# A change to a kernel

A Trainium2 kernel in raw Bass. Each change is traced through the code before it is run; then its result is given, and at the end why.

## The inputs

From the reference program:

~~~python
kernel_name = 'mk_decoder_preln_d2_seqx_r8_f08f6e'
~~~

The reference program's inputs, by name, type and shape:

~~~text
x: float32 [8, 128, 128]
ctx_768: float32 [8, 77, 96]
L0_attn_Wq: float32 [128, 1024]
L0_attn_Wkv: float32 [128, 2048]
L0_attn_Wo: float32 [1024, 128]
L0_attn_bo: float32 [128]
L0_attn_rel_emb: float32 [32, 16]
L0_xattn_Wq: float32 [128, 128]
L0_xattn_bq: float32 [128]
L0_xattn_Wk: float32 [96, 128]
L0_xattn_bk: float32 [128]
L0_xattn_Wv: float32 [96, 128]
L0_xattn_bv: float32 [128]
L0_xattn_Wo: float32 [128, 128]
L0_xattn_bo: float32 [128]
L0_ffn_gate_w: float32 [16, 128]
L0_ffn_expert_bias: float32 [16]
L0_ffn_w_gate: float32 [16, 128, 128]
L0_ffn_w_up: float32 [16, 128, 128]
L0_ffn_w_down: float32 [16, 128, 128]
L0_ffn_shared_gate_w: float32 [128, 128]
L0_ffn_shared_up_w: float32 [128, 128]
L0_ffn_shared_down_w: float32 [128, 128]
L1_attn_Wqkv: float32 [128, 384]
L1_attn_bqkv: float32 [384]
L1_attn_Wout: float32 [128, 128]
L1_attn_bout: float32 [128]
L1_attn_gamma: float32 [128]
L1_attn_beta: float32 [128]
L1_attn_W1: float32 [128, 512]
L1_attn_b1: float32 [512]
L1_attn_W2: float32 [512, 128]
L1_attn_b2: float32 [128]
L1_xattn_Wq: float32 [128, 128]
L1_xattn_bq: float32 [128]
L1_xattn_Wk: float32 [96, 128]
L1_xattn_bk: float32 [128]
L1_xattn_Wv: float32 [96, 128]
L1_xattn_bv: float32 [128]
L1_xattn_Wo: float32 [128, 128]
L1_xattn_bo: float32 [128]
L1_ffn_Wg: float32 [128, 8]
L1_ffn_W1: float32 [8, 128, 512]
L1_ffn_b1: float32 [8, 512]
L1_ffn_W2: float32 [8, 512, 128]
L1_ffn_b2: float32 [8, 128]
~~~

## The kernel

This version passes the check below. Parts that the changes do not touch are left out, as marked.

~~~python
from contextlib import ExitStack
import numpy as np
import concourse.bass as bass
from concourse import mybir
F32 = mybir.dt.float32
BF16 = mybir.dt.bfloat16
F32R = mybir.dt.float32r
ALU = mybir.AluOpType
ACT = mybir.ActivationFunctionType
AX = mybir.AxisListType.X
P = 128
B = 8
T = B * P
# ... lines 14 to 19 left out
CKV = 96
# ... lines 21 to 23 left out
FF = 512
# ... lines 25 to 62 left out
    earlier = (np.arange(P)[:, None] < np.arange(P)[None, :]).astype(np.float32)
# ... lines 64 to 79 left out
def keep_busy(pe, bank, tables, count):
    pick, ident_bf = tables[:2]
    for _ in range(count):
        pe.matmul(bank[:, 0:4 * P], ident_bf[0:CKV, :], pick[:, 0:4, :], start=True, stop=True)
def program(nc, a, out, scratch, spread0):
# ... lines 85 to 95 left out
    xn_all = sb("xn_all", [P, B, P])
    xnT_all = sb("xnT_all", [P, T])
    consts = sb("consts", [P, 2 * P + 2 * H + E1 + HG])
    ident = consts[:, 0:P]
# ... lines 100 to 114 left out
    earlier = sb("earlier", [P, P], BF16)
# ... lines 116 to 124 left out
    tables = (pick, ident_bf, earlier, ones, gate_w, ebias, wg, b2, x_done, routing)
# ... lines 126 to 130 left out
    stats_done, mv_done, rstd_done, normed, turn_done, copied = (
# ... lines 132 to 134 left out
    ln = {"stats_done": stats_done, "mv_done": mv_done, "rstd_done": rstd_done, "normed": normed, "turn_done": turn_done,
          "copied": copied, "ld_rest": ld_rest}
    HB = B // 2
# ... lines 138 to 150 left out
    def attention0():
        SC = float(DH0) ** -0.5
        GROUPS = 4 * B
        BLOCK = 4
        TURN, PV, DOWN, ADD, NORM = 2, 3, 4, 5, 6
        HT = HB * P
# ... lines 157 to 161 left out
        LATE = {GROUPS // 2 + NORM: range(0, HB)} | {GROUPS + NORM - 3 + b: range(HB + b, HB + b + 1) for b in range(HB)}
# ... lines 163 to 187 left out
        with ExitStack() as st:
# ... lines 189 to 214 left out
            sbk = ps("score", (P, 2, 512))
            tb = [ps(f"turn{j}", (P, HG, P)) for j in range(2)]
            pvf = ps("pv")
# ... lines 218 to 233 left out
            ln = {n: sem("n1_" + n) for n in ("made", "rstd", "xn")}
# ... lines 235 to 277 left out
            def _(pe):
# ... lines 279 to 297 left out
                def fill(k_):
                    what, j, of = fills[k_]
                    bank = fb[k_ % 2]
# ... lines 301 to 303 left out
                    else:
                        pe.wait_ge(copied, k_ + 1)
                    if what == "x":
                        for b in j:
                            pe.wait_ge(ln["xn"], b + 1)
# ... lines 309 to 317 left out
                    else:
                        half, hg = divmod(of, NG)
                        pe.wait_ge(copied, half + 1)
# ... lines 321 to 332 left out
                for n in range(len(fills_at)):
# ... lines 334 to 359 left out
                    if 0 <= g < GROUPS:
                        pe.wait_ge(S["normed"], g + 1)
# ... lines 362 to 387 left out
            def _(act):
# ... lines 389 to 398 left out
                act.activation(relT[:, :], p_rel, ACT.Copy).then_inc(S["rel_out"], 1)
# ... lines 400 to 407 left out
                def bias_out(hg):
                    act.wait_ge(S["ld_bias0" if hg == 0 else "ld_bias1"], 16 if hg == 0 else 16 * (NG - 1))
                    act.activation(free(bias0[:, HG * hg, :], [[P, 2], [2 * P, 2], [1, P]]),
                                   free(reversed0[:, HG * hg, P - 1:P], [[2 * P, 2], [P, 2], [-1, P]]),
                                   ACT.Copy).then_inc(S["bias_out"], 1)
                def fill_out(k_):
                    what, j, of = fills[k_]
                    bank = fb[k_ % 2]
# ... lines 416 to 418 left out
                    if what == "x":
                        width = P * len(j)
                        act.activation(xnT_all[:, P * j[0]:P * j[0] + width], bank[:, 0:width], ACT.Copy).then_inc(S["xT_out"], 1)
                    else:
                        if of >= 2:
                            act.wait_ge(S["scores_done"], BLOCK * (of - 1))
                        act.activation((q if what == "q" else k)[of % 2][:, j, :], bank[:, :], ACT.Copy).then_inc(S["qk_out"], 1)
# ... lines 426 to 430 left out
                for n in range(len(fills_at)):
# ... lines 432 to 443 left out
                    if 0 <= g < GROUPS:
# ... lines 445 to 447 left out
                        act.activation(pT[g % 2][:, :, :], tb[g % 2][:, :, :], ACT.Copy).then_inc(S["turned_out"], 1)
# ... lines 449 to 451 left out
            def _(dve):
# ... lines 453 to 455 left out
                for h in range(2):
# ... lines 457 to 464 left out
                    dve.tensor_scalar(var[:, half], mv[:, half, 1], LN_EPS, None, ALU.add).then_inc(mv_done, 1)
                for b in range(B):
                    dve.wait_ge(rstd_done, b // HB + 1)
                    dve.tensor_scalar(xn_all[:, b, :], x_all[:, b, :], mv[:, b, 0:1], rstd[:, b:b + 1],
                                      ALU.subtract, ALU.mult).then_inc(normed, 1)
# ... lines 470 to 485 left out
                for n in range(len(fills_at)):
                    if n < GROUPS:
# ... lines 488 to 495 left out
                        dve.scalar_tensor_tensor(out=pairs(s[n % 3]), in0=scores(), scalar=SC,
                                                 in1=bias0[:, HG * hg:HG * hg + HG, :].rearrange("p (r c) k -> p r (c k)", r=2),
                                                 op0=ALU.mult, op1=ALU.add).then_inc(S["biased"], 1)
# ... lines 499 to 505 left out
                    if 0 <= g < GROUPS:
# ... lines 507 to 509 left out
                        dve.tensor_tensor(p[g % 3][:, :, :], p[g % 3][:, :, :], free(ri[g % 3][:, :], [[1, HG], [0, P]]),
                                          ALU.mult).then_inc(S["normed"], 1)
# ... lines 512 to 520 left out
                    if 0 <= g < GROUPS and place(g)[2] == NG - 1:
# ... lines 522 to 525 left out
                        dve.tensor_tensor(x_all[:, b, :], yb[:, bb, :], x_all[:, b, :], ALU.add).then_inc(S["x_out"], 1)
                        dve.wait_ge(S["x_out"], b + 1)
                        dve.bn_stats(stats[:, b, :], x_all[:, b, :]).then_inc(ln["made"], 1)
                        dve.wait_ge(ln["made"], 3 * b + 1)
                        dve.bn_aggr(mv[:, b, :], stats[:, b, :]).then_inc(ln["made"], 1)
                        dve.wait_ge(ln["made"], 3 * b + 2)
                        dve.tensor_scalar(var[:, b:b + 1], mv[:, b, 1:2], LN_EPS, None, ALU.add).then_inc(ln["made"], 1)
                    g = n - NORM
                    if 0 <= g < GROUPS and place(g)[2] == NG - 1:
                        _, half, _, bb = place(g)
                        b = HB * half + bb
                        dve.wait_ge(ln["rstd"], b + 1)
                        dve.tensor_scalar(xn_all[:, b, :], x_all[:, b, :], mv[:, b, 0:1], rstd[:, b:b + 1],
                                          ALU.subtract, ALU.mult).then_inc(ln["xn"], 1)
            @block.gpsimd
            def _(pool):
# ... lines 542 to 548 left out
                pool.tensor_copy(ident_bf[:, :], ident).then_inc(S["made"], 1)
# ... lines 550 to 557 left out
                pool.wait_ge(normed, B)
                pool.tensor_tensor(x_all[:, :, :], x_all[:, :, :], free(bo_a0, [[0, B], [1, P]]),
                                   ALU.add).then_inc(S["with_bias"], 1)
                pool.tensor_copy(pick[:, :, :].rearrange("p e m -> p (e m)"), pick_f[:, :]).then_inc(S["made"], 1)
                def rstd_of(b):
                    pool.wait_ge(ln["made"], 3 * b + 3)
                    pool.tensor_tensor(rstd[:, b:b + 1], var[:, b:b + 1], eps_pow[:, b:b + 1],
                                       ALU.pow).then_inc(ln["rstd"], 1)
# ... lines 566 to 571 left out
                for b in range(B):
                    rstd_of(b)
    def cross_attention(l, buffers, banks, following, rows_at=None):
        SC = float(DH) ** -0.5
        STEPS = 2 * B
        SLOTS = B + 2
        EXP, TURN, PV = 1, 2, 3
        OUT, BACK, NORM, SLOT, ADD, STATS = PV + 1, PV + 2, PV + 3, PV + 4, PV + 5, PV + 6
# ... lines 580 to 586 stand in the diff
        back = bk[:, :].rearrange("p (h c) -> p h c", c=32)
        SPARE = HG * NKV
        names = ("q_done", "q_out", "scores_done", "scores_read", "max_done", "shifted", "exp_done", "turn_done",
                 "turned_out", "pv_done", "o_out", "back_done", "recip_done", "normed", "slot_done", "oT_out",
                 "y_done", "with_bias", "x_out", "stats_done", "aggr_done", "var_done", "rstd_done", "xn_done",
                 "xT_out", "pv_zeroed")
        if not xsem:
            xsem.update({n: gsem("x_" + n) for n in names})
        S = xsem
        one_layer = {"q_done": 2, "q_out": 2, "with_bias": 1, "pv_zeroed": 1, "slot_done": SLOTS}
        one_layer |= {n: STEPS for n in ("scores_done", "scores_read", "max_done", "shifted", "exp_done",
                                         "turn_done", "turned_out", "pv_done")}
        since = {n: l * one_layer.get(n, B) for n in names}
        bank_read = "scores_read" if l == 0 else "shifted"
        lent = {"y": sbk[0][:, 0, :], "score": [sbk[0][:, 1, :], sbk[1][:, 0, :], sbk[1][:, 1, :]],
                "turn": [tb[:, 0, :], tb[:, 1, :]], "pv": ob[:, :], "back": bk[:, :]}
# ... lines 603 to 606 left out
        def scores(n):
            return sbk[n % 2][:, :, 0:HG * NKV].rearrange("p u (h k) -> p u h k", h=HG)
        def tensor(pe):
            beside, rest = next_tensor(pe)
            def queries(j):
                if l == 0:
# ... lines 613 to 622 stand in the diff
            def scores_of(n):
# ... lines 624 to 635 stand in the diff
                    mm = pe.matmul(sbk[n % 2][:, u, 0:HG * NKV], q[at:at + 32, P * b:P * b + P],
                                   kblk[l][at:at + 32, b, :], start=True, stop=True)
                mm.then_inc(S["scores_done"], 1)
            def step(n):
                b = batch_at(n, ADD)
                if b is not None:
                    pe.wait_ge(S["oT_out"], since["oT_out"] + b + 1)
                    if n >= STEPS:
                        pe.wait_ge(S["shifted"], since["shifted"] + STEPS)
                    else:
                        pe.wait_ge(S[bank_read], since[bank_read] + n - 1)
                    if b >= 1:
# ... lines 648 to 655 stand in the diff
                k, odd = divmod(n - SLOT, 2)
                if not odd and 0 <= k < SLOTS:
                    if k < B:
                        pe.wait_ge(S["normed"], since["normed"] + k + 1)
                        mm = pe.transpose(bk[:, 0:P], o[k % 2][:, :], ident)
# ... lines 661 to 663 left out
                    if k >= 2:
                        pe.wait_ge(S["xn_done"], since["xn_done"] + k - 1)
                        mm = pe.transpose(bk[:, P:2 * P], xn_all[:, k - 2, :], ident)
                    mm.then_inc(S["slot_done"], 1)
                if n == TURN and l == 0:
                    keep_busy(pe, tb[:, 0, :], tables, 10)
                k = n - TURN
                if 0 <= k < STEPS:
# ... lines 672 to 674 left out
                    for u in range(2):
                        for j in range(HG):
                            mm = pe.transpose(tb[0:NKV, u, P * j:P * j + P], p[k % WEIGHTS][:, u, j, :], ident)
                    mm.then_inc(S["turn_done"], 1)
                k = n - PV
# ... lines 680 to 685 stand in the diff
                        hg = 2 * (k % 2) + u
                        for j in range(HG):
                            mm = pe.matmul(ob[32 * j:32 * j + VW, P * hg:P * hg + P], vx[l][:, b, HG * hg + j, :],
                                           pT[k % KEEP][:, u, P * j:P * j + P], start=True, stop=True)
                    mm.then_inc(S["pv_done"], 1)
                b = batch_at(n, BACK)
# ... lines 692 to 698 stand in the diff
                        pe.wait_ge(S["xT_out"], since["xT_out"] + b - 2)
                    for hg in range(4):
                        mm = pe.transpose(bk[:, P * hg:P * hg + P], oS[b % 2][:, P * hg:P * hg + P], ident)
                    mm.then_inc(S["back_done"], 1)
                if late:
                    scores_of(n)
                beside(n)
            return queries, step, rest
        def scalar(act):
# ... lines 708 to 716 stand in the diff
                if not odd and 0 <= k < SLOTS:
                    act.wait_ge(S["slot_done"], since["slot_done"] + k + 1)
                    if k < B:
                        if k >= 2:
                            act.wait_ge(S["y_done"], since["y_done"] + k - 1)
                        act.activation(oT[k % 2][:, :], bk[:, 0:P], ACT.Copy).then_inc(S["oT_out"], 1)
                    if k >= 2:
                        act.activation(xnT_all[:, P * (k - 2):P * (k - 1)], bk[:, P:2 * P],
                                       ACT.Copy).then_inc(S["xT_out"], 1)
                k = n - EXP
                if 0 <= k < STEPS:
# ... lines 728 to 733 left out
                if 0 <= k < STEPS:
# ... lines 735 to 737 left out
                    act.activation(pT[k % KEEP][:, :, :], tb[0:NKV, :, :], ACT.Copy).then_inc(S["turned_out"], 1)
                b = batch_at(n, OUT)
                if b is not None:
# ... lines 741 to 743 left out
                    act.activation(oS[b % 2][:, :], ob[:, :], ACT.Copy).then_inc(S["o_out"], 1)
                beside(n)
            return queries_out, step, rest
        def vector(dve):
            beside, rest = next_vector(dve)
            def zero():
                dve.memset(ob[:, :], 0.0).then_inc(S["pv_zeroed"], 1)
            def step(n):
# ... lines 752 to 762 left out
                if b is not None:
                    dve.wait_ge(S["y_done"], since["y_done"] + b + 1)
                    dve.wait_ge(S["with_bias"], since["with_bias"] + (1 if l == 0 else b // HB + 1))
                    dve.tensor_tensor(x_all[:, b, :], sbk[n % 2][:, 0, SPARE:SPARE + P], x_all[:, b, :],
                                      ALU.add).then_inc(S["x_out"], 1)
# ... lines 768 to 780 left out
                if b is not None:
# ... lines 782 to 784 left out
                    dve.tensor_scalar(var[:, b:b + 1], mv[:, b, 1:2], LN_EPS, None,
                                      ALU.add).then_inc(S["var_done"], 1)
                b = batch_at(n, NORM)
                if b is not None:
# ... lines 789 to 793 left out
                    dve.tensor_tensor(o[b % 2][:, :].rearrange("p (h d) -> p h d", d=DH), back[:, :, 0:DH],
                                      free(r[:, 0:1], [[1, H], [0, DH]]), ALU.mult).then_inc(S["normed"], 1)
                beside(n)
            return zero, step, rest
        def gpsimd(pool):
            early, rest = next_gpsimd(pool)
            def with_bias(first, count):
                part = x_all[:, first:first + count, :]
                pool.tensor_tensor(part, part, free(bo, [[0, count], [1, P]]), ALU.add).then_inc(S["with_bias"], 1)
            def step(n):
# ... lines 804 to 809 left out
                if b is not None:
# ... lines 811 to 814 left out
                    pool.tensor_scalar(xn_all[:, b, :], x_all[:, b, :], mv[:, b, 0:1], rstd[:, b:b + 1],
                                       ALU.subtract, ALU.mult).then_inc(S["xn_done"], 1)
            return early, with_bias, step, rest
        return (STEPS, STATS, END), next_sync, tensor, scalar, vector, gpsimd
    def chain(st):
        sb, ps, sem = tools(st, "x0_")
        home = sb("home", [P, B * KEYCOLS + 2 * T])
        late = sb("late", [P, 5 * T])
        sbk = [ps(f"score{j}", (P, 2, 512)) for j in range(2)]
        tb = ps("turn", (P, 2, 512))
        ob = ps("pv", (P, 4 * P))
# ... lines 826 to 832 left out
        def first_mixture(lent, x_at):
            sb, _, sem = tools(st, "e0_")
            return mixture0(sb, sem, lent, x_at, spread0, x_all, xnT_all, consts, tables, we_hi, we_lo, we_split, late,
                            second_attention)
        def second_attention(lent, m_at, m_parts):
# ... lines 838 to 843 left out
            def second_mixture(free_keys):
                def placed(lent, x_at):
                    sb, _, sem = tools(st, "m1_")
                    return mixture1(a, sb, sem, lent, x_at, m_at, m_parts, home, late, free_keys, x_all, xnT_all, consts,
# ... lines 848 to 850 left out
            return attention1(a, sb, sem, lent, m_at, home, late, kblk[0], vm, ln, x_all, xn_all, xnT_all,
                              consts, rows, cols, eps_pow, tables, second_cross)
        at_home = carve(home)
        (STEPS, STATS, END), sync, tensor, scalar, vector, gpsimd = cross_attention(
            0, buffers_in(at_home, at_home, at_home, at_home, sb), (sbk, tb, ob, bk), first_mixture)
# ... lines 856 to 905 left out
def split_weights(dve, comb, experts, parts, rest, split, before=0):
# ... lines 907 to 917 left out
def mixture0(sb, sem, banks, x_at, spread, x_all, xnT_all, consts, tables, w_hi, w_lo, w_split, late,
             following):
    ident = consts[:, 0:P]
    _, _, _, _, gate_w, ebias, _, _, _, routing = tables
    HALF = T // 2
    HB = B // 2
# ... lines 924 to 955 left out
    S = {n: sem(n) for n in names} | routing
# ... lines 957 to 983 left out
    def tensor(pe):
# ... lines 985 to 1016 left out
        def down(u):
            e, half = UNITS[u]
            pe.wait_ge(S["lo_done"], u + 1)
            if u == FIRST_OF[1]:
                pe.wait_ge(x_at["xT_out"], B)
            product(yb[half], e, 2, h_hi[u % 2][:, :], h_lo[u % 2][:, :], u == FIRST_OF[half],
                    u == LAST_OF[half]).then_inc(S["y_done"], 1)
# ... lines 1024 to 1066 left out
    def scalar(act):
        next_beside, next_rest = next_scalar(act)
        def x_high(half):
            act.wait_ge(x_at["xT_out"], HB * (half + 1))
            act.activation(x_hi[:, of_half(half)], xnT_all[:, of_half(half)], ACT.Copy).then_inc(S["x_hi_done"], 1)
# ... lines 1072 to 1090 left out
        def high_part(u):
# ... lines 1092 to 1094 left out
            act.activation(h_hi[u % 2][:, :], h[u % 2][:, :], ACT.Copy).then_inc(S["hi_done"], 1)
        def combine_out(half):
            act.wait_ge(S["wT_turned"], half + 1)
            act.activation(wT[:, of_half(half)], rbank[half][0:E0, :], ACT.Copy).then_inc(S["wT_ready"], 1)
        def y_out(half):
            act.wait_ge(S["y_done"], LAST_OF[half] + 1)
            act.activation(yT[half][:, :], yb[half], ACT.Copy).then_inc(S["yT_out"], 1)
# ... lines 1102 to 1144 left out
    def vector(dve):
# ... lines 1146 to 1200 left out
        def add_out(half):
            dve.wait_ge(S["turn_done"], half + 1)
            xp = x_all[:, HB * half:HB * half + HB, :]
            dve.tensor_tensor(xp, rb.rearrange("p (b d) -> p b d", d=P), xp, ALU.add).then_inc(S["added"], 1)
# ... lines 1205 to 1235 left out
def attention1(a, sb, sem, banks, m_at, home, late, old_keys, vm, ln, x_all, xn_all, xnT_all, consts, rows, cols,
               eps_pow, tables, following):
    bout, b2, gamma, beta = (rows[:, k, :] for k in (2, 3, 4, 5))
    ident = consts[:, 0:P]
# ... lines 1240 to 1242 left out
    NF = FF // P
    STEPS = 2 * B
    SPLIT = 512
    GROUPS = [[c for c in CLASSES if c[3] < SPLIT], [c for c in CLASSES if c[3] >= SPLIT]]
# ... lines 1247 to 1255 left out
    HB = B // 2
    HT = HB * P
    wqkv = sb("wqkv", [P, 3 * P])
    wout = sb("wout", [P, P])
    w1 = sb("w1", [P, FF])
    w2 = sb("w2", [P, NF, P])
# ... lines 1262 to 1273 left out
    lent = carve(late)
# ... lines 1275 to 1277 left out
    hT = lent("hT", [P, T])
    beta_b2 = sb("beta_b2", [P, P])
    rl = keys_or_relu[:, 0:NF * T].rearrange("p (f t) -> p f t", f=NF)
# ... lines 1281 to 1284 left out
    ld = ln["ld_rest"]
    def sync(sp):
        sp.dma_start(wqkv[:, :], a["L1_attn_Wqkv"]).then_inc(ld, 16)
        sp.dma_start(wout[:, :], a["L1_attn_Wout"]).then_inc(ld, 16)
        sp.dma_start(w1[:, :], a["L1_attn_W1"]).then_inc(ld, 16)
        sp.dma_start(w2[:, :, :], a["L1_attn_W2"].rearrange("(f p) d -> p f d", p=P)).then_inc(ld, 16)
        def rest():
            x_sync(sp)
        return rest
# ... lines 1294 to 1303 stand in the diff
             "shifted", "exp_done", "turn_done", "turned_out", "pv_done", "normed",
             "oT_done", "oT_out", "y_done", "step", "var_ready", "rstd_ready", "h_ready", "hT_done", "hT_out",
             "up_done", "relu_done", "down_done", "x_ready", "summed", "h_scaled", "xn_done", "xn_turned")
    S = {n: sem(n) for n in names}
    LOADS_SINCE = 16
    NORMS_SINCE = {"mv_done": B + 2, "rstd_done": 2, "normed": B, "turn_done": B, "copied": 2}
    TAIL = m_at["HALF_END"]
    UNITS = m_at["UNITS"]
# ... lines 1312 to 1321 stand in the diff
        return free(t, [[0, HB], [1, P]])
    def tensor(pe):
        x_queries, x_step, x_rest = x_tensor(pe)
        def rows_turned(h):
# ... lines 1326 to 1329 left out
            for b in range(HB * h, HB * h + HB):
                pe.wait_ge(*normed("normed", b + 1))
                mm = pe.transpose(turn_bank[h][:, P * (b % HB):P * (b % HB) + P], xn_all[:, b, :], ident)
            mm.then_inc(ln["turn_done"], HB)
        def queries_and_keys(h):
            pe.wait_ge(*normed("copied", h + 1))
# ... lines 1336 to 1338 left out
            for j in (1, 0):
                pe.matmul(qk_bank[2 * h + j][:, :], wqkv[:, P * j:P * j + P], xnT_all[:, HT * h:HT * h + HT],
                          start=True, stop=True).then_inc(S["qk_done"], 1)
        def values(b):
# ... lines 1343 to 1347 left out
            for h0, nh, at, n_rows in VALUES:
                lhs = xnT_all[:, P * b:P * b + P] if at is None else xk[:, b, at:at + n_rows]
# ... lines 1350 to 1377 left out
        def outputs(n):
            b, g = divmod(n, 2)
            pe.wait_ge(S["turned_out"], n + 1)
            if g == 0:
                pe.wait_ge(S["v_out"], b + 1)
                if b >= 2:
                    pe.wait_ge(S["normed"], b - 1)
                elif b == 1:
# ... lines 1386 to 1390 left out
        def out_turned(h):
            for b in range(HB * h, HB * h + HB):
                pe.wait_ge(S["normed"], b + 1)
                mm = pe.transpose(o_bank[h][:, P * (b % HB):P * (b % HB) + P], o[:, b, :], ident)
# ... lines 1395 to 1401 left out
        def h_turned(h):
            pe.wait_ge(S["h_ready"], h + 1)
            pe.wait_ge(S["oT_out"], h + 1)
            for b in range(HB * h, HB * h + HB):
                mm = pe.transpose(o_bank[h][:, P * (b % HB):P * (b % HB) + P], hh[:, b, :], ident)
            mm.then_inc(S["hT_done"], 1)
        def up(h):
# ... lines 1409 to 1453 stand in the diff
                scores(n)
            if 1 <= n <= STEPS:
                weights_turned(n - 1)
            if n >= 2:
                outputs(n - 2)
        def beside(u):
            if u == TURN_AT:
# ... lines 1461 to 1465 left out
        def rest(last_turned):
            for n in range(EARLY, STEPS + 2):
# ... lines 1468 to 1480 left out
                if n == STEPS:
                    pe.wait_ge(S["shifted"], STEPS)
                    pe.wait_ge(S["v_out"], B)
                    up(0)
            finish()
        return beside, rest
    def scalar(act):
        x_queries_out, x_step, x_rest = x_scalar(act)
# ... lines 1489 to 1494 left out
        def weights_out(n):
# ... lines 1496 to 1498 left out
            if n % 2 == 0:
                act.activation(pT[0][:, :, :], tb[0][:, :, :], ACT.Copy).then_inc(S["turned_out"], 1)
            else:
                act.activation(pT[1][:, 0, :], tb[1][:, 0, :], ACT.Copy)
                act.activation(pT[1][0:80, 1, :], tb[1][0:80, 1, :], ACT.Copy).then_inc(S["turned_out"], 1)
        def out_out(h):
            act.wait_ge(S["oT_done"], h + 1)
            act.activation(oT[:, HT * h:HT * h + HT], o_bank[h][:, :], ACT.Identity,
                           bias=cols[:, 8:9]).then_inc(S["oT_out"], 1)
        def h_out(h):
            act.wait_ge(S["hT_done"], h + 1)
            act.activation(hT[:, HT * h:HT * h + HT], o_bank[h][:, :], ACT.Identity, scale=cols[:, 13:14],
                           bias=cols[:, 14:15]).then_inc(S["hT_out"], 1)
# ... lines 1512 to 1518 stand in the diff
            act.activation(xnT_all[:, HT * h:HT * h + HT], turn_bank[h][:, :], ACT.Copy).then_inc(ln["copied"], 1)
        def queries_and_keys_out(h):
            for k, j in enumerate((1, 0)):
# ... lines 1522 to 1530 stand in the diff
            if u == PROJECT_AT:
                queries_and_keys_out(0)
            if u == UNITS - 1:
                act.preload_act_table(ACT.Exp)
        def rest(last_out):
            for n in range(STEPS + 1):
                if n < STEPS:
# ... lines 1538 to 1545 left out
                    queries_and_keys_out(1)
                if n == OT0:
                    out_out(0)
                if n == HT0:
# ... lines 1550 to 1563 stand in the diff
        x_early, x_with_bias, x_step, x_rest = x_gpsimd(pool)
        def block_keys(b):
            pool.wait_ge(S["qk_out"], 2 * (b // HB) + 1)
            for h0, nh, stride, col in CLASSES:
# ... lines 1568 to 1571 left out
                                   ALU.mult).then_inc(S["kb_done"], 1)
        def rstd_of(k, h):
            at = slice(HB * h, HB * h + HB)
            pool.wait_ge(S["var_ready"], k)
# ... lines 1576 to 1586 stand in the diff
            for b in range(HB):
                ins = pool.tensor_scalar(hh[:, b, :], y[:, b, :], mv[:, b, 0:1], rstd[:, b:b + 1], ALU.subtract, ALU.mult)
# ... lines 1589 to 1602 stand in the diff
        def row_rstd(h):
            at = slice(HB * h, HB * h + HB)
            pool.wait_ge(*normed("mv_done", h + 1))
            pool.tensor_tensor(rstd[:, at], var[:, at], eps_pow[:, at], ALU.pow).then_inc(ln["rstd_done"], 1)
# ... lines 1607 to 1609 left out
        def with_bias(h):
            pool.wait_ge(*normed("turn_done", HB * (h + 1)))
            pool.tensor_tensor(halves(xn_all)[h], halves(xn_all)[h], row(bout), ALU.add).then_inc(S["x_ready"], 1)
        def rest():
# ... lines 1614 to 1621 left out
            for h in range(2):
                pool.tensor_tensor(halves(x_all)[h], halves(x_all)[h], row(beta), ALU.add).then_inc(S["x_ready"], 1)
            pool.tensor_tensor(beta_b2[:, :], beta, b2, ALU.add).then_inc(S["x_ready"], 1)
            second_half_of_stage()
        return beside, rest
    def vector(dve):
        steps = [0]
        x_zero, x_step, x_rest = x_vector(dve)
# ... lines 1630 to 1634 left out
        def shift(n):
            b, g = divmod(n, 2)
            bank = sbk[n % 2]
# ... lines 1638 to 1644 left out
            for h0, nh, keys, c0 in parts:
                steps[0] += 1
                dve.wait_ge(S["step"], steps[0])
                ins = dve.tensor_tensor(free(s[n % 4][:, c0:c0 + nh * keys], [[keys, nh], [1, keys]]),
                                        free(bank[:, c0:c0 + nh * keys], [[keys, nh], [1, keys]]),
# ... lines 1650 to 1652 left out
        def values_out(b):
            dve.wait_ge(S["scores_done"], 2 * b + 2)
            for n_rows, h0, h1 in ((P, 0, 10), (80, 10, 16)):
                src = sbk[1][0:n_rows, V_AT + DH * h0:V_AT + DH * h1].rearrange("p (h d) -> p h d", d=DH)
# ... lines 1657 to 1659 left out
        def normalised(b):
            dve.wait_ge(S["pv_done"], 2 * b + 2)
            own_values(dve.reciprocal(r[:, b % 2, :], ob[b % 2][:, :, DH]))
            dve.tensor_tensor(o[:, b, :].rearrange("p (h d) -> p h d", d=DH), ob[b % 2][:, :, 0:DH],
                              free(r[:, b % 2, :], [[1, H], [0, DH]]), ALU.mult).then_inc(S["normed"], 1)
        def statistics(t, h):
# ... lines 1666 to 1668 left out
            dve.tensor_scalar(var[:, HB * h:HB * h + HB], mv[:, HB * h:HB * h + HB, 1], LN_EPS, None,
                              ALU.add).then_inc(S["var_ready"], 1)
        ys = halves(y)
        def with_y(h):
            dve.wait_ge(S["y_done"], h + 1)
# ... lines 1674 to 1717 stand in the diff
            own_values(*[dve.bn_stats(st6[:, b, :], x_all[:, b, :]) for b in range(first, first + count)])
        def row_variance(h):
            own_values(*[dve.bn_aggr(mv[:, b, :], st6[:, b, :]) for b in range(HB * h, HB * h + HB)])
            dve.tensor_scalar(var[:, HB * h:HB * h + HB], mv[:, HB * h:HB * h + HB, 1], LN_EPS, None,
                              ALU.add).then_inc(ln["mv_done"], 1)
        def row_norm(b):
            dve.wait_ge(*normed("rstd_done", b // HB + 1))
            dve.tensor_scalar(xn_all[:, b, :], x_all[:, b, :], mv[:, b, 0:1], rstd[:, b:b + 1],
                              ALU.subtract, ALU.mult).then_inc(ln["normed"], 1)
        def repeated(h, of):
            dve.wait_ge(*normed("copied", h + 1))
            for reps, stride, keys, at in of:
                dve.tensor_copy(free(xk[:, HB * h, at:at + 1], [[XK, HB], [keys, reps], [1, keys]]),
                                free(xnT_all[:, HT * h:HT * h + 1], [[P, HB], [0, reps], [stride, keys]])).then_inc(
# ... lines 1732 to 1774 left out
def mixture1(a, sb, sem, banks, x_at, m_at, m_parts, home, late, free_keys, x_all, xnT_all, consts, tables, we_hi, we_lo):
    ident = consts[:, 0:P]
    rank = consts[:, 2 * P + 2 * H:2 * P + 2 * H + E1]
    pick, ident_bf, earlier, ones, _, _, wg, b2, x_done, routing = tables
    NF = FF // P
# ... lines 1780 to 1784 left out
    w1 = [raw[j][0] for j in range(2)]
    w2 = [raw[j][1].rearrange("p (f d) -> p f d", f=NF) for j in range(2)]
# ... lines 1787 to 1815 left out
    S = {n: sem(n) for n in names} | routing
# ... lines 1817 to 1833 left out
    def split_expert(pool, e, j, lot, first=False):
        pool.wait_ge(landed[j], 32 * (lot + 1))
        if not first:
            pool.wait_ge(S["h_done"], NF * (2 * (e - 1) + 1 - j))
# ... lines 1838 to 1847 left out
    turned = cb[0][0:CKV, :].bitcast(BF16)
    def sync(sp):
        loads(sp)
        sp.wait_ge(S["y_done"], 1)
        with sp.Fori(1, E1 // 2, 1) as i:
            for j in range(2):
                sp.wait_ge(S["w2_split"], 2 * (2 * i + j - 1))
                load(sp, j, 2 * i + j)
                sp.wait_ge(S["gelu_done"], NF * (4 * i + j - 1))
                load_bias(sp, j, 2 * i + j)
    def tensor(pe):
# ... lines 1859 to 1868 left out
        def hidden(u, f, j, half, first=False):
            part = slice(HALF * half, HALF * half + HALF)
            if not first or u >= 1:
                pe.wait_ge(S["gelu_done"], NF * (u - 1) + f + 1)
# ... lines 1873 to 1889 left out
        def output(u, k, j, expert_splits, first=False, halfway=None):
# ... lines 1891 to 1893 left out
            for f in range(NF):
                if f == NF // 2 and halfway is not None:
                    halfway()
                pe.wait_ge(S["lo_done"], NF * u + f + 1)
# ... lines 1898 to 1900 left out
        def beside(n):
            if n == 16:
                pe.wait_ge(x_at["shifted"], 4 * B)
                pe.transpose(b2_turned, b2[:, :], ident[0:E1, 0:E1]).then_inc(S["b2_done"], 1)
# ... lines 1905 to 1927 left out
        def rest():
# ... lines 1929 to 1934 left out
            pe.wait_ge(S["gelu_done"], 3 * NF + 1)
# ... lines 1936 to 1961 left out
    def scalar(act):
        def x_high(half):
            part = slice(HALF * half, HALF * half + HALF)
            act.wait_ge(x_at["xT_out"], B + 4 * half + 4)
            act.activation(x_hi[:, part], xnT_all[:, part], ACT.Copy).then_inc(S["x_hi_done"], 1)
        def gelu(u, k, j, f):
            act.wait_ge(S["h_done"], NF * u + f + 1)
            act.activation(h[k % 2][f], hb[f], ACT.Gelu, bias=b1[j][:, f:f + 1]).then_inc(S["gelu_done"], 1)
        def high(u, k, f):
            act.wait_ge(S["gelu_done"], NF * u + f + 1)
            act.activation(h_hi[k % 2][f], h[k % 2][f], ACT.Copy).then_inc(S["hi_done"], 1)
        def buffers_free(u, first=False):
            if not first or u >= 2:
                act.wait_ge(S["lo_done"], NF * (u - 1))
# ... lines 1976 to 1984 left out
        def weight(u, k, first=False):
# ... lines 1986 to 1988 left out
            act.activation(cs[k % 2][:, :], cb[k % 2], ACT.Copy).then_inc(S["c_out"], 1)
# ... lines 1990 to 2180 left out
~~~

## The check

Each version is built for the chip and then run in the instruction-level simulator with its race detector on. The run must end, and the outputs must be finite and agree with the reference within bounds. A version can fail by a data race, a semaphore race, a deadlock, NaN or inf, wrong values, a read of memory that it has not written, or a refusal by the build. The simulator fills memory that was never written with NaN and refuses most reads of bytes that still belong to an earlier tile.

## Change 1, to the kernel above

~~~diff
--- before.py
+++ after.py
@@ -580,7 +580,7 @@
         WEIGHTS = TURN - EXP + 1
         KEEP = PV - TURN + 1
         END = 2 * SLOTS + SLOT
-        LATE = 6
+        TURN_AT, LATE = 6, 7
         bo = (bo_x0, bo_x1)[l]
         q, s, p, pT, oS, m, r, o, oT = buffers
         sbk, tb, ob, bk = banks
@@ -613,10 +613,8 @@
                     bank = sbk[j][:, 0, :]
                 else:
                     pe.wait_ge(*rows_at["turned"](j))
-                    bank = sbk[0][:, j, :]
-                    if j == 0:
-                        pe.wait_ge(*rows_at["up_read"])
-                    else:
+                    bank = (sbk[0], sbk[LATE % 2])[j][:, 0, :]
+                    if j == 1:
                         pe.wait_ge(S[bank_read], since[bank_read] + LATE - 1)
                 pe.matmul(bank, wqx[l][:, :], xnT_all[:, 512 * j:512 * j + 512], start=True,
                           stop=True).then_inc(S["q_done"], 1)
@@ -624,12 +622,9 @@
                 b = n // 2
                 if n == 0:
                     pe.wait_ge(S["q_out"], since["q_out"] + (2 if l == 0 else 1))
-                    pe.wait_ge(S["pv_zeroed"], since["pv_zeroed"] + 1)
                 if n >= 2:
                     pe.wait_ge(S[bank_read], since[bank_read] + n - 1)
-                if l == 1 and n == 1:
-                    pe.wait_ge(*rows_at["down_read"])
-                if l == 1 and n == LATE:
+                if l == 1 and n == STEPS // 2:
                     pe.wait_ge(S["q_out"], since["q_out"] + 2)
                 for u in range(2):
                     at = 32 * (2 * (n % 2) + u)
@@ -648,8 +643,11 @@
                         pe.wait_ge(S["x_out"], since["x_out"] + b)
                     pe.matmul(sbk[n % 2][:, 0, SPARE:SPARE + P], oT[b % 2][:, :], wox[l][:, :], start=True,
                               stop=True).then_inc(S["y_done"], 1)
-                late = l == 1 and n == LATE
-                if late:
+                late = l == 1 and n in (TURN_AT, LATE)
+                if l == 1 and n == TURN_AT:
+                    pe.wait_ge(S[bank_read], since[bank_read] + n - 1)
+                    rows_at["turn"](pe, sbk[n % 2][:, 0, :])
+                elif late:
                     queries(1)
                 elif n < STEPS:
                     scores_of(n)
@@ -680,6 +678,8 @@
                 if 0 <= k < STEPS:
                     b = k // 2
                     pe.wait_ge(S["turned_out"], since["turned_out"] + k + 1)
+                    if k == 0:
+                        pe.wait_ge(S["pv_zeroed"], since["pv_zeroed"] + 1)
                     if k % 2 == 0 and b >= 1:
                         pe.wait_ge(S["o_out"], since["o_out"] + b)
                     for u in range(2):
@@ -692,7 +692,7 @@
                 if b is not None:
                     pe.wait_ge(S["o_out"], since["o_out"] + b + 1)
                     if b == 0 and l == 1:
-                        pe.wait_ge(*rows_at["turned"](1))
+                        pe.wait_ge(*rows_at["down_read"])
                     if b >= 1:
                         pe.wait_ge(S["oT_out"], since["oT_out"] + b)
                     if b >= 3:
@@ -708,9 +708,12 @@
             beside, rest = next_scalar(act)
             def queries_out(j):
                 act.wait_ge(S["q_done"], since["q_done"] + j + 1)
-                act.activation(q[:, 512 * j:512 * j + 512], sbk[j][:, 0, :] if l == 0 else sbk[0][:, j, :], ACT.Identity,
+                act.activation(q[:, 512 * j:512 * j + 512], (sbk[j] if l == 0 else (sbk[0], sbk[LATE % 2])[j])[:, 0, :],
+                               ACT.Identity,
                                bias=cols[:, 3 * l:3 * l + 1]).then_inc(S["q_out"], 1)
             def step(n):
+                if l == 1 and n == TURN_AT:
+                    rows_at["turn_out"](act, sbk[n % 2][:, 0, :])
                 if l == 1 and n == LATE:
                     queries_out(1)
                 k, odd = divmod(n - SLOT, 2)
@@ -1294,10 +1297,10 @@
     sbk, spare, pv = banks["score"], banks["spare"], banks["pv"]
     tb = [k.rearrange("p (j t) -> p j t", t=P) for k in banks["turn"]]
     ob = [k[:, 0:H * (DH + 1)].rearrange("p (h d) -> p h d", h=H) for k in pv]
-    ob_rows = [k[:, :].rearrange("p (b d) -> p b d", b=HB) for k in pv]
+    down_rows = [k[:, :].rearrange("p (b d) -> p b d", b=HB) for k in (pv[0], spare[0])]
     tb_rows = [k.rearrange("p j t -> p (j t)") for k in tb]
     o_bank, y_bank = [spare[0], tb_rows[0]], [spare[1], tb_rows[1]]
-    up_bank = [spare[1], spare[0], sbk[0], sbk[1]]
+    up_bank = [[spare[1], spare[0], sbk[0], sbk[1]], [spare[0], pv[0], spare[0], pv[0]]]
     turn_bank = [pv[0], spare[0]]
     qk_bank = [pv[0], spare[1], spare[0], spare[1]]
     names = ("xk0_ready", "xk1_ready", "qk_done", "qk_out", "v_out", "kb_done", "scores_done",
@@ -1312,10 +1315,17 @@
     ROOT_AT, NORM_AT, TURN_AT, PROJECT_AT, REPEAT_AT = TAIL + 5, TAIL + 5, TAIL + 8, TAIL + 10, UNITS - 2
     def normed(name, count):
         return ln[name], NORMS_SINCE[name] + count
-    rows_at = {"turned": lambda h: normed("copied", 2 + h + 1), "up_read": (S["relu_done"], 2 * NF),
-               "down_read": (S["summed"], 4)}
+    def next_turned(pe, bank, h):
+        for b in range(HB * h, HB * h + HB):
+            pe.wait_ge(S["xn_done"], b + 1)
+            mm = pe.transpose(bank[:, P * (b % HB):P * (b % HB) + P], xn_all[:, b, :], ident)
+        mm.then_inc(S["xn_turned"], 1)
+    def next_out(act, bank, h):
+        act.wait_ge(S["xn_turned"], h + 1)
+        act.activation(xnT_all[:, HT * h:HT * h + HT], bank, ACT.Copy).then_inc(ln["copied"], 1)
+    rows_at = {"turned": lambda h: normed("copied", 2 + h + 1), "down_read": (S["summed"], 4),
+               "turn": lambda pe, bank: next_turned(pe, bank, 1), "turn_out": lambda act, bank: next_out(act, bank, 1)}
     (X_STEPS, X_STATS, X_END), x_sync, x_tensor, x_scalar, x_vector, x_gpsimd = following(rows_at, xk)
-    HALF1_AT = 3
     def halves(ap):
         return [ap[:, HB * h:HB * h + HB, :] for h in range(2)]
     def row(t):
@@ -1409,45 +1419,39 @@
             pe.wait_ge(S["hT_out"], h + 1)
             if h == 0:
                 pe.wait_ge(S["summed"], 1)
+            if h == 1:
+                pe.wait_ge(S["relu_done"], NF)
+                pe.wait_ge(S["summed"], 2)
             for f in range(NF):
-                if h == 1:
-                    pe.wait_ge(S["relu_done"], f + 1)
-                pe.matmul(up_bank[f][:, :], w1[:, P * f:P * f + P], hT[:, HT * h:HT * h + HT],
+                if h == 1 and f >= 2:
+                    pe.wait_ge(S["relu_done"], NF + f - 1)
+                pe.matmul(up_bank[h][f][:, :], w1[:, P * f:P * f + P], hT[:, HT * h:HT * h + HT],
                           start=True, stop=True).then_inc(S["up_done"], 1)
         def down(h):
+            if h == 0:
+                pe.wait_ge(S["normed"], B - 1)
+            else:
+                pe.wait_ge(S["relu_done"], 2 * NF)
             for b in range(HB * h, HB * h + HB):
                 for f in range(NF):
                     pe.wait_ge(S["relu_done"], NF * h + f + 1)
-                    mm = pe.matmul(ob_rows[h][:, b % HB, :], rl[:, f, P * b:P * b + P], w2[:, f, :],
+                    mm = pe.matmul(down_rows[h][:, b % HB, :], rl[:, f, P * b:P * b + P], w2[:, f, :],
                                    start=(f == 0), stop=(f == NF - 1))
             mm.then_inc(S["down_done"], 1)
-        def next_turned(h):
-            bank = (tb_rows[1], spare[0])[h]
-            if h == 0:
-                pe.wait_ge(S["summed"], 2)
-            else:
-                pe.wait_ge(S["relu_done"], 2 * NF)
-            for b in range(HB * h, HB * h + HB):
-                pe.wait_ge(S["xn_done"], b + 1)
-                mm = pe.transpose(bank[:, P * (b % HB):P * (b % HB) + P], xn_all[:, b, :], ident)
-            mm.then_inc(S["xn_turned"], 1)
         def finish():
+            down(0)
             out_turned(1)
             projected(1)
-            down(0)
+            next_turned(pe, sbk[1], 0)
+            x_queries(0)
             h_turned(1)
+            x_step(0)
+            x_step(1)
             up(1)
+            x_step(2)
             down(1)
-            next_turned(0)
-            keep_busy(pe, tb_rows[0], tables, 3)
-            x_queries(0)
-            keep_busy(pe, tb_rows[0], tables, 3)
-            for n in range(X_END):
+            for n in range(3, X_END):
                 x_step(n)
-                if n in (0, 1):
-                    keep_busy(pe, tb_rows[0], tables, 4)
-                if n == HALF1_AT:
-                    next_turned(1)
             x_rest()
         def step(n):
             if n < STEPS:
@@ -1512,7 +1516,7 @@
         def relu(h):
             for f in range(NF):
                 act.wait_ge(S["up_done"], NF * h + f + 1)
-                act.activation(rl[:, f, HT * h:HT * h + HT], up_bank[f][:, :], ACT.Relu,
+                act.activation(rl[:, f, HT * h:HT * h + HT], up_bank[h][f][:, :], ACT.Relu,
                                bias=cols[:, 9 + f:10 + f]).then_inc(S["relu_done"], 1)
         def rows_out(h):
             act.wait_ge(*normed("turn_done", HB * (h + 1)))
@@ -1522,9 +1526,6 @@
                 act.wait_ge(S["qk_done"], 2 * h + k + 1)
                 act.activation((q, kk)[j][:, HT * h:HT * h + HT], qk_bank[2 * h + j][:, :], ACT.Identity,
                                bias=cols[:, 6 + j:7 + j]).then_inc(S["qk_out"], 1)
-        def next_out(h):
-            act.wait_ge(S["xn_turned"], h + 1)
-            act.activation(xnT_all[:, HT * h:HT * h + HT], (tb_rows[1], spare[0])[h], ACT.Copy).then_inc(ln["copied"], 1)
         def beside(u):
             if u == TURN_AT:
                 rows_out(0)
@@ -1550,14 +1551,14 @@
                     h_out(0)
             relu(0)
             out_out(1)
+            next_out(act, sbk[1][:, :], 0)
+            x_queries_out(0)
             h_out(1)
+            x_step(0)
+            x_step(1)
             relu(1)
-            next_out(0)
-            x_queries_out(0)
-            for n in range(X_END):
+            for n in range(2, X_END):
                 x_step(n)
-                if n == HALF1_AT:
-                    next_out(1)
             x_rest()
         return beside, rest
     def gpsimd(pool):
@@ -1576,11 +1577,14 @@
             pool.tensor_tensor(rstd[:, at], var[:, at], eps_pow[:, at], ALU.pow).then_inc(S["rstd_ready"], 1)
         def h_scaled(h):
             ns, hs = halves(xn_all)[h], halves(hh)[h]
-            pool.wait_ge(S["summed"], h + 1)
+            pool.wait_ge(S["summed"], 2 * h + 1)
             pool.wait_ge(S["h_ready"], h + 1)
             pool.tensor_tensor(ns, hs, row(gamma), ALU.mult).then_inc(S["x_ready"], 1)
             pool.wait_ge(S["x_ready"], h + 6)
             pool.tensor_tensor(ns, ns, row(beta_b2[:, :]), ALU.add).then_inc(S["h_scaled"], 1)
+        def next_with_bias(h):
+            pool.wait_ge(S["xn_done"], HB * (h + 1))
+            x_with_bias(HB * h, HB)
         def second_half_of_stage():
             rstd_of(1, 0)
             pool.wait_ge(S["rstd_ready"], 1)
@@ -1589,14 +1593,15 @@
             ins.then_inc(S["h_ready"], 1)
             h_scaled(0)
             x_early(0)
-            rstd_of(2, 1)
+            rstd_of(2, 0)
+            rstd_of(3, 0)
+            rstd_of(4, 1)
+            next_with_bias(0)
             h_scaled(1)
-            for k, h in ((3, 0), (4, 0), (5, 1), (6, 1)):
-                rstd_of(k, h)
-                if k in (4, 6):
-                    pool.wait_ge(S["xn_done"], HB * (h + 1))
-                    x_with_bias(HB * h, HB)
             x_early(1)
+            rstd_of(5, 1)
+            rstd_of(6, 1)
+            next_with_bias(1)
             for n in range(2 * B + X_STATS):
                 x_step(n)
             x_rest()
@@ -1674,44 +1679,50 @@
             dve.wait_ge(S["x_ready"], h + 1)
             dve.tensor_tensor(ys[h], y_bank[h][:, :].rearrange("p (b d) -> p b d", d=P), halves(xn_all)[h],
                               ALU.add).then_inc(S["summed"], 1)
-            dve.wait_ge(S["summed"], h + 1)
+            dve.wait_ge(S["summed"], 2 * h + 1)
             statistics(y, h)
         def with_down(h):
             dve.wait_ge(S["down_done"], h + 1)
             dve.wait_ge(S["h_scaled"], h + 1)
-            dve.tensor_tensor(ys[h], ob_rows[h], halves(xn_all)[h], ALU.add).then_inc(S["summed"], 1)
-            dve.wait_ge(S["summed"], h + 3)
+            dve.tensor_tensor(ys[h], down_rows[h], halves(xn_all)[h], ALU.add).then_inc(S["summed"], 1)
+            dve.wait_ge(S["summed"], 2 * h + 2)
             statistics(y, h)
             own_values(*[dve.scalar_tensor_tensor(out=y[:, b, :], in0=y[:, b, :], scalar=mv[:, b, 0:1], in1=gamma,
                                                   op0=ALU.subtract, op1=ALU.mult) for b in range(HB * h, HB * h + HB)])
         def next_rows(h):
-            dve.wait_ge(S["rstd_ready"], 2 * h + 3)
+            dve.wait_ge(S["rstd_ready"], 3 * h + 2)
             dve.wait_ge(S["x_ready"], 4)
             own_values(*[dve.scalar_tensor_tensor(out=x_all[:, b, :], in0=y[:, b, :], scalar=rstd[:, b:b + 1],
                                                   in1=x_all[:, b, :], op0=ALU.mult, op1=ALU.add)
                          for b in range(HB * h, HB * h + HB)])
             statistics(x_all, h)
         def next_norm(h):
-            dve.wait_ge(S["rstd_ready"], 2 * h + 4)
+            dve.wait_ge(S["rstd_ready"], 3 * h + 3)
             for b in range(HB * h, HB * h + HB):
                 dve.tensor_scalar(xn_all[:, b, :], x_all[:, b, :], mv[:, b, 0:1], rstd[:, b:b + 1],
                                   ALU.subtract, ALU.mult).then_inc(S["xn_done"], 1)
-        def finish():
-            with_y(1)
-            dve.wait_ge(S["rstd_ready"], 2)
-            for b in range(HB, B):
+        def h_normed(h):
+            dve.wait_ge(S["rstd_ready"], 3 * h + 1)
+            for b in range(HB * h, HB * h + HB):
                 ins = dve.tensor_scalar(hh[:, b, :], y[:, b, :], mv[:, b, 0:1], rstd[:, b:b + 1], ALU.subtract, ALU.mult)
             ins.then_inc(S["h_ready"], 1)
+        def finish():
             with_down(0)
             next_rows(0)
+            with_y(1)
             next_norm(0)
+            h_normed(1)
+            x_step(0)
+            x_step(1)
+            x_step(2)
+            dve.wait_ge(S["relu_done"], 2 * NF)
             x_zero()
             with_down(1)
-            x_step(0)
+            x_step(3)
             next_rows(1)
-            x_step(1)
+            x_step(4)
             next_norm(1)
-            for n in range(2, 2 * B + X_STATS):
+            for n in range(5, 2 * B + X_STATS):
                 x_step(n)
             x_rest()
         def row_statistics(first, count):
~~~

### Trace

1. Hunks in diff order.
 - `TURN_AT, LATE = 6, 7` replaces `LATE = 6`.
 - `queries(1)` for l=1 moves to `sbk[LATE % 2][:, 0, :]`, and the `up_read` wait goes.
 - `scores_of` loses its `pv_zeroed` and `down_read` waits. Its `q_out` wait for 2 moves from n=LATE to n=`STEPS // 2`, which is 8.
 - `step(n)` gains `rows_at["turn"]` at n=6 into `sbk[n % 2][:, 0, :]`; `late` covers n=6 and 7.
 - `pv_zeroed` is waited at PV, k=0, and `bk` now waits for `down_read`.
 - ACT: `queries_out` follows the new bank, and `turn_out` runs at n=6.
 - attention1: `down_rows`, `up_bank[h]`, `next_turned` and `next_out` with a bank argument.
 - `up`, `down`, `finish` on PE, ACT and DVE, and the pool order with the `summed`, `var_ready` and `rstd_ready` counts.

2. Do the renumbered counts agree?
 - DVE order is `with_y(0)`, `with_down(0)`, `next_rows(0)`, `with_y(1)`, `with_down(1)`, `next_rows(1)`.
 - `summed` is 1 for y0, 2 for down0, 3 for y1, 4 for down1. Waits `2*h+1` and `2*h+2` give 1, 3 and 2, 4.
 - `var_ready` runs 1 (h0), 2 (h0), 3 (h0), 4 (h1), 5 (h1), 6 (h1). The pool calls are (1,0), (2,0), (3,0), (4,1), (5,1), (6,1).
 - `rstd_ready`: `next_rows` waits 2 and 5, `next_norm` 3 and 6, `h_normed(1)` 4. All agree.

3. Are the attention1 bank reuses covered?
 - `down(0)` writes pv[0]. Its last attention reader is b=6, and `normed` 7 (`B - 1`) is waited.
 - `next_turned` into sbk[1] needs `relu(0)` finished. `xn_done` 4 follows `with_down(0)`, which follows `down_done` 1, which follows `relu_done` 4.
 - `up(1)` writes spare[0] and pv[0]. `relu_done` NF covers spare[0], and `summed` 2 covers DVE's read of pv[0]. Trips f=2 and f=3 wait for NF+1 and NF+2, the reads of f=0 and f=1.
 - `down(1)` writes spare[0] after `relu_done` 2*NF.
 These hold.

4. Is there a deadlock in the interleave?
 - PE: `h_turned(1)`, steps 0 and 1, `up(1)`, step 2, `down(1)`. ACT: `h_out(1)`, steps 0 and 1, `relu(1)`, step 2. DVE: `h_normed(1)`, steps 0 to 2, wait `relu_done` 8, `x_zero`, `with_down(1)`.
 - ACT step 1 (exp of 0) needs `shifted` 1 from DVE step 0, which needs PE's scores 0. PE step 2 turns p[0] after ACT step 1. `down(1)` needs `relu(1)`, which needs `up(1)`. PV of k=0 is at PE step 3, after `x_zero` can run.
 - DVE step 4 and `next_norm(1)` come before anything PE step 6 needs: `shifted` 5 and `xn_done` 8.
 No cycle appears in the printed lines. What `x_early(1)` does in its new place is left out.

5. PSUM `ob`: is it zeroed before PV? `x_zero` increments `pv_zeroed`, and PV with k=0 now waits for it before its first matmul. That closes the moved wait for both layers.

6. PE step n=6, l=1.
 - `pe.wait_ge(S[bank_read], since[bank_read] + n - 1)` waits for `shifted` 5, so scores 4 have left sbk[0].
 - `rows_at["turn"](pe, sbk[n % 2][:, 0, :])` then writes four 128-column transposes over sbk[0][:, 0, 0:512] and increments `xn_turned` to 2.
 - ACT's step 6 begins with `turn_out`, which waits for `xn_turned` 2, reads the same 512 columns and increments `ln["copied"]`.
 - `late` is true at n=6, so the same PE step ends in `scores_of(6)`. It writes `sbk[n % 2][:, u, 0:HG * NKV]`; u=0 is sbk[0], bank 0, columns from 0, on top of the turned rows.

7. Which wait stands between ACT's read and that write?
 - `scores_of(6)` itself waits for `shifted` 5, already met. Its `q_out` waits stand at n==0 and n==8 only.
 - TURN at n=6 has k=4. Its wait lines are left out, but exp of k=4 is ACT step 5, and the copy that frees `tb` (k=3) is ACT step 5 too.
 - PV has k=3 and waits for `turned_out` 4, which is ACT step 5.
 - BACK, for b=0 one step earlier, waits for `o_out` 1, given before ACT's step 6 by its place in the pipeline, and for `summed` 4 from DVE.
 - SLOT starts at n=7, and the `copied` 4 wait is in `queries(1)`, at n=7.
 None is met only by an ACT instruction after `turn_out`. ACT being FIFO gives no help, since every awaited ACT increment precedes the copy. PE may therefore write sbk[0] bank 0 while ACT reads it.

8. Does n=7 repeat this?
 - `queries(1)` writes sbk[1][:, 0, :] after `copied` 4 and `shifted` 6. `queries_out(1)` on ACT reads it at ACT step 7 and raises `q_out` to 2.
 - The same PE step ends in `scores_of(7)`, which writes sbk[1][:, 0, 0:HG*NKV] after `shifted` 6.
 - Its neighbours wait for exp of k=5 (ACT step 6), `turned_out` 5 (ACT step 6) and `normed` 1 (DVE). `q_out` 2 is waited only in `scores_of(8)`, one step later.
 - In the version before, `n == LATE` put that wait in the very `scores_of` that followed the queries. Here it comes too late, a second unordered pair.

9. Can the engines order it anyway? The Trainium skill's PSUM page says that a TensorE write and a ScalarE access to one bank and quadrant at once raise a collision, and that the hardware does not arbitrate. Different queues need a semaphore, and none is present in either place.

10. Weighing. The counts, the attention1 banks and the progress of the engines hold in the printed lines. The first fault reached is at step 6: PE's `scores_of(6)` against ACT's copy of the turned rows. Step 7 has the same fault between `scores_of(7)` and `queries_out(1)`. The missing order holds on every schedule, so the race detector should report it even if the timing spares the values. The forecast is a data race in PSUM.

Verdict before the run: it fails with a data race (chance of passing: 8 in 100).

### Result

The version failed with a data race.

~~~text
PsumBankConflict: PSUM bank conflict (core 0): PE WRITE(x0_score0) and the earlier Activation READ(x0_score0) both use PSUM bank 0, partitions 0-31, and nothing orders them: the earlier instruction is Activation instruction #422 and engine PE is only synchronized with Activation instructions through #421.
Prior Instruction I-5181 : ACT Activation wait:S[a1_xn_turned]>=2 out=[dt.float32@xnT_all_set+512:[[1024, 128], [1, 512]]] in=[dt.float32@x0_score0_set:[[1024, 128], [1, 512]], 0, 1, 0] func=ActivationFunctionType.Copy  update:S[ln_copied]++1
Current Instruction I-3813 :  PE Matmult wait:S[x_shifted]>=21 out=[dt.float32@x0_score0_set:[[1024, 128], [1, 308]]] in=[dt.float32@kblk1_set+924:[[2464, 32], [1, 308]], dt.float32@x0_home_set+4480:[[7808, 32], [1, 128]]] start_tensor_calc=True stop_tensor_calc=True tile_size=(32, 128) tile_position=(0, 0) 
~~~

## Trying a fix

Steps 6 to 8 found it: I-5181, waiting for `a1_xn_turned` 2, is `turn_out`; I-3813, waiting only for `x_shifted` 21 (16 + 5), is `scores_of(6)`. PE knows Activation through #421, not #422. `scores_of(6)` needs `copied`, and `scores_of(7)` needs `q_out` 2.

~~~diff
--- before.py
+++ after.py
@@ -625,5 +625,7 @@
                 if n >= 2:
                     pe.wait_ge(S[bank_read], since[bank_read] + n - 1)
-                if l == 1 and n == STEPS // 2:
+                if l == 1 and n == TURN_AT:
+                    pe.wait_ge(*rows_at["turned"](1))
+                if l == 1 and n == LATE:
                     pe.wait_ge(S["q_out"], since["q_out"] + 2)
                 for u in range(2):
~~~

The waits stand directly before the score matmuls, after `next_turned` and `queries(1)`, so each ACT read is complete before its bank is overwritten. The `q_out` wait at 7 also covers step 8. New waits could deadlock, but ACT performs each copy at the start of its step, and its preceding step needs nothing from the late scores. A later fault hidden by the first conflict remains the main risk. Chance of passing: 84 in 100.

The patched version passed the check.

The pass confirms an order that clears the reported pair; the patched version was not run on a chip. The `copied` wait cures the fault. The patch text says that "`scores_of(7)` needs `q_out` 2", but an earlier wait in the same PE step appears to give that order already, as shown in the hindsight below. Neither hunk was tested alone, so the pass does not show that the `q_out` hunk was needed. That ACT's preceding step "needs nothing from the late scores" rests partly on left-out lines. Both waits, each with its own test of `n`, could also stand under `if late:`, before `scores_of(n)`.

## Why change 1 failed

A wait for the reader of a bank's earlier contents does not cover the reader of data put there since. The message requires an order between two engines' accesses to one bank and quadrant; the Trainium skill's PSUM page adds that the chip does not arbitrate, and raises `PSUM_COLLISION`. Before the change, `next_turned(1)` used `spare[0]`, not a score bank. The chip is exposed too: the scores can also overwrite rows not yet copied (not run).

The trace in hindsight. Steps 6 and 7 decided it. Counts given there, such as `shifted` 5 and `copied` 4, are relative; the absolute values are 21 and 6. Step 7's TURN waits and its use of `batch_at`, and step 4's reading of `x_early(1)` and of DVE's signal of `shifted`, rest on left-out lines. Step 8 missed a wait. At PE step 7, PV has k=4 and b=2, so `if k % 2 == 0 and b >= 1:` makes PE wait for `o_out` 2 (relative) before it reaches `scores_of(7)`. ACT raises `o_out` 2 in its step 6, before `queries_out(1)`, but BACK for b=1 at n=7 also makes PE wait for `oT_out` 1 (relative), which ACT raises at SLOT k=0 in its step 7, after `queries_out(1)`. On that reading, which rests on the left-out `batch_at`, the second pair is ordered. Step 8's "a second unordered pair" and "too late", step 9's "none is present in either place" and step 10's "the same fault" are then false. The failing run did not report that pair. The pass also supports the counts, bank reuse and progress of steps 2 to 5 in the simulator.

To carry over. When a PSUM bank is borrowed inside a pipeline step for an extra transpose or product, check that the next write to it is ordered after the read that evacuates the borrowed data. A wait for the increment of that read gives the order, and so does a wait for the increment of a later compute instruction of the same in-order engine. The bank's older reader wait covers only the previous tenant.
